# A change to a kernel

A Trainium2 kernel in Tile for eight cores. Each change is traced through the code before it is run; then its result is given, and at the end why.

## The inputs

From the reference program:

~~~python
kernel_name = 'mk_prb_d1_jaxref_r4_ac90a2'
_drawn_inputs = setup_float32
def setup_float32(seed: int=0):
    np.random.seed(seed)
    _w = jnp.asarray
    def _L0_attn_setup():
        import jax, jax.numpy as jnp
        import numpy as np
        EMBED_DIM = 256
        NUM_HEADS = 16
        HEAD_DIM = EMBED_DIM // NUM_HEADS
        B, T = (2, 512)
        key = jax.random.key(0)
        ks = jax.random.split(key, 7)
        s = 0.02
        return {'x': jax.random.normal(ks[0], (B, T, EMBED_DIM), dtype=jnp.float32), 'Wq': jax.random.normal(ks[1], (EMBED_DIM, EMBED_DIM), dtype=jnp.float32) * s, 'bq': jax.random.normal(ks[2], (EMBED_DIM,), dtype=jnp.float32) * s, 'Wkv': jax.random.normal(ks[3], (2 * HEAD_DIM, EMBED_DIM), dtype=jnp.float32) * s, 'bkv': jax.random.normal(ks[4], (2 * HEAD_DIM,), dtype=jnp.float32) * s, 'Wo': jax.random.normal(ks[5], (EMBED_DIM, EMBED_DIM), dtype=jnp.float32) * s, 'bo': jax.random.normal(ks[6], (EMBED_DIM,), dtype=jnp.float32) * s}
    _L0_attn_in = _L0_attn_setup()
    def _L0_ffn_setup():
        import jax, jax.numpy as jnp
        import numpy as np
        from jax import lax
        TOP_K = 1
        key = jax.random.key(0)
        ks = jax.random.split(key, 9)
        B, N, C = (4, 512, 256)
        E, L, R = (6, 100, 16)
        return {'feats': jax.random.normal(ks[0], (B, N, C), jnp.float32), 'A': jax.random.normal(ks[1], (E, L, R), jnp.float32) * 0.05, 'B': jax.random.normal(ks[2], (E, R, C), jnp.float32) * 0.05, 'w_gate': jax.random.normal(ks[3], (C, E), jnp.float32) * 0.02, 'wt_w': jax.random.normal(ks[4], (C, C), jnp.float32) * (1.0 / np.sqrt(C)), 'wt_b': jax.random.normal(ks[5], (C,), jnp.float32) * 0.01, 'wd_w': jax.random.normal(ks[6], (C, C), jnp.float32) * (1.0 / np.sqrt(C)), 'wd_b': jax.random.normal(ks[7], (C,), jnp.float32) * 0.01, 'scale': jnp.full((1,), 0.001, jnp.float32)}
    _L0_ffn_in = _L0_ffn_setup()
    _d = {'L0_attn_x': _L0_attn_in['x'], 'L0_attn_Wq': _L0_attn_in['Wq'], 'L0_attn_bq': _L0_attn_in['bq'], 'L0_attn_Wkv': _L0_attn_in['Wkv'], 'L0_attn_bkv': _L0_attn_in['bkv'], 'L0_attn_Wo': _L0_attn_in['Wo'], 'L0_attn_bo': _L0_attn_in['bo'], 'L0_ffn_A': _L0_ffn_in['A'], 'L0_ffn_B': _L0_ffn_in['B'], 'L0_ffn_w_gate': _L0_ffn_in['w_gate'], 'L0_ffn_wt_w': _L0_ffn_in['wt_w'], 'L0_ffn_wt_b': _L0_ffn_in['wt_b'], 'L0_ffn_wd_w': _L0_ffn_in['wd_w'], 'L0_ffn_wd_b': _L0_ffn_in['wd_b'], 'L0_ffn_scale': _L0_ffn_in['scale']}
    _x0 = _d['L0_attn_x']
    _d['L0_attn_x'] = jax.random.normal(jax.random.fold_in(jax.random.key(0), 1), (16, 512, 256), dtype=_x0.dtype)
    del _x0
    return _d
def setup_float32(seed=0):
    import zlib
    import numpy as np
    out = dict(_drawn_inputs(seed))
    spreads = {}
    factors = {'L0_attn_Wq': 8.0,
     'L0_attn_bq': 8.0,
     'L0_attn_Wkv': 8.0,
     'L0_attn_bkv': 8.0,
     'L0_attn_Wo': 8.0,
     'L0_attn_bo': 5.436,
     'L0_ffn_A': 8.0,
     'L0_ffn_B': 8.0,
     'L0_ffn_w_gate': 8.0,
     'L0_ffn_wt_w': 8.0,
     'L0_ffn_wt_b': 8.0,
     'L0_ffn_wd_w': 8.0,
     'L0_ffn_wd_b': 8.0}
    for name, (base, spread) in spreads.items():
        noise = np.random.default_rng([zlib.crc32(name.encode()), seed]).standard_normal(out[name].shape)
        drawn = base * np.exp(spread * noise) if base else spread * noise
        out[name] = jnp.asarray(drawn.astype(out[name].dtype))
    for name, factor in factors.items():
        out[name] = (out[name] * factor).astype(out[name].dtype)
    return out
def setup_inputs():
    return {k: jnp.asarray(v).astype(jnp.bfloat16) for k, v in setup_float32(0).items()}
~~~

## The kernel

This version passes the check below.

~~~python
from concourse import bass, mybir
from concourse.masks import make_identity
from concourse.kernels.custom_comms.mesh import tile_mesh_allgather_device
BF = mybir.dt.bfloat16
F32 = mybir.dt.float32
ALU = mybir.AluOpType
ACTF = mybir.ActivationFunctionType
AX = mybir.AxisListType
SHIFT = 60.0
BIG = float(2**19)
LOG_TINY = -103.97208
LOG_EPS = -15.942385
def input_shard_spec():
    return {"L0_attn_x": (("core_a", "core_b", "hbm"), None, None)}
def kernel(tc, ins, outs):
    nc = tc.nc
    out = outs[0]
    x = ins["L0_attn_x"]
    with (
        tc.sbuf_pool(name="const", bufs=1) as cp,
        tc.sbuf_pool(name="work", bufs=2) as wp,
        tc.sbuf_pool(name="probs", bufs=4) as pp,
        tc.psum_pool(name="psa", bufs=1) as psa,
        tc.psum_pool(name="psb", bufs=1) as psb,
        tc.psum_pool(name="po", bufs=1) as po,
        tc.psum_pool(name="pm", bufs=2) as pm,
        tc.manual_schedule(),
    ):
        xb = [cp.tile([128, 4, 256], BF, name=f"xb{b}") for b in range(2)]
        xv = [x[b].rearrange("(p t) c -> p t c", t=4) for b in range(2)]
        def load(eng, name, shape, src):
            t = cp.tile(shape, BF, name=name)
            eng.dma_start(t[:], src)
            return t
        nc.sync.dma_start(xb[0][:, 0:2], xv[0][:, 0:2])
        nc.scalar.dma_start(xb[0][:, 2:4], xv[0][:, 2:4])
        kp_ = lambda n: ins[n].rearrange("(k p) e -> p k e", p=128)
        row = lambda ap, n: ap.rearrange("(o c) -> o c", o=1).broadcast_to([n, ap.shape[0]])
        wq = load(nc.sync, "wq", [128, 2, 256], kp_("L0_attn_Wq"))
        wkv = load(nc.scalar, "wkv", [32, 256], ins["L0_attn_Wkv"][:, :])
        nc.scalar.preload_act_table_set("natural_log_exp_and_others")
        braw = cp.tile([32, 16], BF, name="braw")
        nc.sync.dma_start(braw[0:16, :], ins["L0_attn_bq"].rearrange("(h d) -> h d", d=16))
        nc.sync.dma_start(braw[16:17, :], ins["L0_attn_bkv"][0:16].rearrange("(o d) -> o d", o=1))
        bvb = load(nc.sync, "bvb", [128, 16], row(ins["L0_attn_bkv"][16:32], 128))
        At = load(nc.sync, "At", [100, 6, 16], ins["L0_ffn_A"].rearrange("e l r -> l e r"))
        Bt = load(nc.sync, "Bt", [96, 256], ins["L0_ffn_B"].rearrange("e r c -> (e r) c"))
        wt = load(nc.sync, "wt", [128, 2, 256], kp_("L0_ffn_wt_w"))
        wd = load(nc.sync, "wd", [128, 2, 256], kp_("L0_ffn_wd_w"))
        wo = load(nc.sync, "wo", [128, 2, 256], kp_("L0_attn_Wo"))
        scl = load(nc.sync, "scl", [128, 1], row(ins["L0_ffn_scale"], 128))
        wtb = load(nc.sync, "wtb", [128, 2], ins["L0_ffn_wt_b"].rearrange("(k p) -> p k", p=128))
        wdb = load(nc.sync, "wdb", [1, 256], row(ins["L0_ffn_wd_b"], 1))
        bob = load(nc.sync, "bob", [128, 256], row(ins["L0_attn_bo"], 128))
        nc.sync.dma_start(xb[1][:], xv[1])
        wg = load(nc.sync, "wg", [128, 2, 6], kp_("L0_ffn_w_gate"))
        ident = cp.tile([128, 128], BF, name="ident")
        make_identity(nc, ident[:])
        epsb = cp.tile([128, 1], F32, name="epsb")
        nc.vector.memset(epsb[:], 1e-5)
        wqT = cp.tile([128, 2, 16, 32], BF, name="wqT")
        nc.vector.memset(wqT[:], 0.0)
        wkT = cp.tile([128, 2, 4, 32], BF, name="wkT")
        nc.vector.memset(wkT[:], 0.0)
        bpad = cp.tile([32, 4, 32], BF, name="bpad")
        nc.gpsimd.memset(bpad[:], 0.0)
        nc.gpsimd.memset(bpad[:, :, 16:17], 1.0)
        nc.gpsimd.memset(bpad[0:16, :, 16:17], -4.0 * SHIFT)
        wvT = cp.tile([128, 2, 16], BF, name="wvT")
        vaug = [cp.tile([128, 4, 17], BF, name=f"vaug{b}") for b in range(2)]
        nc.vector.memset(vaug[0][:], 1.0)
        nc.vector.memset(vaug[1][:], 1.0)
        nc.gpsimd.tensor_copy(bpad[0:17, :, 0:16],
                              braw[0:17, :].rearrange("p (o d) -> p o d", o=1).broadcast_to([17, 4, 16]))
        bmask = cp.tile([96, 6], BF, name="bmask")
        nc.gpsimd.memset(bmask[:], 1.0)
        nc.gpsimd.affine_select(out=bmask[:], in_=bmask[:], compare_op=ALU.is_ge, fill=0.0, base=0,
                                pattern=[[-16, 6]], channel_multiplier=1)
        nc.gpsimd.affine_select(out=bmask[:], in_=bmask[:], compare_op=ALU.is_ge, fill=0.0, base=15,
                                pattern=[[16, 6]], channel_multiplier=-1)
        AI = cp.tile([128, 6, 100], BF, name="AI")
        nc.gpsimd.memset(AI[96:128], 1.0)
        nc.gpsimd.affine_select(out=AI[96:128], in_=AI[96:128], compare_op=ALU.is_equal, fill=0.0, base=0,
                                pattern=[[-1, 6], [0, 100]], channel_multiplier=1)
        nzm = cp.tile([120, 5], BF, name="nzm")
        nc.gpsimd.memset(nzm[:], 1.0)
        for e in range(6):
            nc.gpsimd.affine_select(out=nzm[:], in_=nzm[:], compare_op=ALU.not_equal, fill=0.0, base=-100 * e,
                                    pattern=[[120, 5]], channel_multiplier=1)
        GA = cp.tile([120, 5, 104], BF, name="GA")
        nc.gpsimd.memset(GA[:], 1.0)
        BW1 = cp.tile([128, 2, 104], BF, name="BW1")
        nc.gpsimd.memset(BW1[:], 0.0)
        e102 = cp.tile([1, 104], BF, name="e102")
        nc.gpsimd.memset(e102[:], 0.0)
        nc.gpsimd.memset(e102[:, 102:103], 1.0)
        zT = [cp.tile([128, 512], BF, name=f"zT{b}") for b in range(2)]
        ewt = cp.tile([128, 4, 6], F32, name="ewt")
        for e in range(6):
            nc.gpsimd.memset(ewt[:, :, e:e + 1], float(6 - e))
        mbs = cp.tile([128, 4, 8], BF, name="mbs")
        nc.gpsimd.memset(mbs[:], 0.0)
        def mt(shape, dt=F32):
            return pm.tile(shape, dt, name="m", tag="m")
        xn = [cp.tile([128, 4, 256], BF, name=f"xn{b}") for b in range(2)]
        xnT = [cp.tile([128, 2, 4, 128], BF, name=f"xnT{b}") for b in range(2)]
        lnst = [cp.tile([128, 4, 6], F32, name=f"lnst{b}") for b in range(2)]
        lnmv = [cp.tile([128, 4, 2], F32, name=f"lnmv{b}") for b in range(2)]
        lnr = [cp.tile([128, 2, 4], F32, name=f"lnr{b}") for b in range(2)]
        def ln_stats(b, t):
            nc.vector.bn_stats(lnst[b][:, t, :], xb[b][:, t, :])
            nc.vector.bn_aggr(lnmv[b][:, t, :], lnst[b][:, t, :])
        def ln_rstd(b, t0, t1):
            nc.scalar.activation(lnr[b][:, 0, t0:t1], lnmv[b][:, t0:t1, 1], ACTF.Ln, bias=epsb[:])
            nc.scalar.activation(lnr[b][:, 1, t0:t1], lnr[b][:, 0, t0:t1], ACTF.Exp, scale=-0.5)
        def ln_norm(b, t):
            nc.vector.tensor_scalar(xn[b][:, t, :], xb[b][:, t, :], lnmv[b][:, t, 0:1], lnr[b][:, 1, t:t + 1],
                                    ALU.subtract, ALU.mult)
        def ln_T(b, h, copy):
            tp = mt([128, 2, 2, 128], BF)
            for t in range(2):
                for k in range(2):
                    nc.tensor.transpose(tp[:, k, t, :], xn[b][:, 2 * h + t, k * 128:(k + 1) * 128], ident[:])
            copy(xnT[b][:, :, 2 * h:2 * h + 2, :], tp[:])
        bqT = cp.tile([128, 16], F32, name="bqT")
        bkT = cp.tile([128, 1], F32, name="bkT")
        tqk = {}
        def prep_q_mm():
            tq = tqk[0] = psa.tile([128, 2, 256], BF, name="tq", tag="sa")
            for k in range(2):
                for o in range(2):
                    nc.tensor.transpose(tq[:, k, o * 128:(o + 1) * 128], wq[:, o, k * 128:(k + 1) * 128], ident[:])
        def prep_q_ev():
            nc.scalar.activation(wqT[:, :, :, 0:16], tqk[0][:].rearrange("p k (h d) -> p k h d", d=16), ACTF.Copy,
                                 scale=0.25)
        def prep_kv_mm():
            tk = tqk[1] = psb.tile([128, 2, 32], BF, name="tk", tag="sb")
            for k in range(2):
                nc.tensor.transpose(tk[:, k, :], wkv[:, k * 128:(k + 1) * 128], ident[0:32, 0:32])
        def prep_kv_ev():
            tk = tqk[1]
            nc.vector.tensor_copy(wkT[:, :, :, 0:16],
                                  tk[:, :, 0:16].rearrange("p k (o d) -> p k o d", o=1).broadcast_to([128, 2, 4, 16]))
            nc.vector.tensor_copy(wvT[:], tk[:, :, 16:32])
        def prep_b():
            tb = po.tile([128, 32], BF, name="tb", tag="o")
            nc.tensor.transpose(tb[:], bpad[:].rearrange("p j d -> p (j d)"), ident[0:32, 0:32])
            nc.vector.tensor_scalar(bqT[:], tb[:, 0:16], 0.25, None, ALU.mult)
            nc.vector.tensor_copy(bkT[:], tb[:, 16:17])
        woT = cp.tile([128, 2, 256], BF, name="woT")
        wdTs = cp.tile([128, 2, 256], BF, name="wdTs")
        wtT = cp.tile([128, 2, 256], BF, name="wtT")
        sclf = cp.tile([128, 1], F32, name="sclf")
        def prep_T(dst, src, scale=None):
            t = mt([128, 2, 256], BF)
            for k in range(2):
                for o in range(2):
                    nc.tensor.transpose(t[:, k, o * 128:(o + 1) * 128], src[:, o, k * 128:(k + 1) * 128], ident[:])
            if scale is None:
                nc.vector.tensor_copy(dst[:], t[:])
            else:
                nc.vector.tensor_scalar(dst[:], t[:], scale, None, ALU.mult)
        AT = cp.tile([96, 100], BF, name="AT")
        BT = cp.tile([128, 2, 96], BF, name="BT")
        BW = cp.tile([104, 256], BF, name="BW")
        wdbs = cp.tile([1, 256], BF, name="wdbs")
        def prep_A():
            ta = mt([96, 100], BF)
            nc.tensor.transpose(ta[:], At[:].rearrange("l e r -> l (e r)"), ident[0:100, 0:100])
            nc.vector.tensor_copy(AT[:], ta[:])
            nc.gpsimd.tensor_tensor(AI[0:96], AT[:].rearrange("p (o l) -> p o l", o=1).broadcast_to([96, 6, 100]),
                                    bmask[:].rearrange("p (e o) -> p e o", o=1).broadcast_to([96, 6, 100]), ALU.mult)
        def prep_GA():
            tg = mt([120, 5, 102], BF)
            for i in range(5):
                nc.tensor.transpose(tg[:, i, :], AI[0:102].rearrange("p e l -> p (e l)")[:, i * 120:(i + 1) * 120],
                                    ident[0:102, 0:102])
            nc.vector.tensor_tensor(GA[:, :, 0:102], tg[:],
                                    nzm[:].rearrange("p (i o) -> p i o", o=1).broadcast_to([120, 5, 102]), ALU.mult)
        def prep_B():
            tb = mt([128, 2, 96], BF)
            for k in range(2):
                nc.tensor.transpose(tb[:, k, :], Bt[:, k * 128:(k + 1) * 128], ident[0:96, 0:96])
            nc.vector.tensor_copy(BT[:], tb[:])
        def prep_BW1():
            t = mt([128, 2, 96])
            for d in range(2):
                for c in range(2):
                    nc.tensor.matmul(t[:, d, :], wtT[:, c, d * 128:(d + 1) * 128], BT[:, c, :],
                                     start=c == 0, stop=c == 1)
            nc.vector.tensor_copy(BW1[:, :, 0:96], t[:])
            nc.gpsimd.tensor_copy(BW1[:, :, 96:102],
                                  wtb[:].rearrange("p (k o) -> p k o", o=1).broadcast_to([128, 2, 6]))
            nc.gpsimd.tensor_scalar(wdbs[:], wdb[:], sclf[0:1, :], None, ALU.mult)
        def prep_BW():
            t = mt([104, 256])
            for d in range(2):
                nc.tensor.matmul(t[:], BW1[:, d, :], wdTs[:, d, :], start=d == 0, stop=False)
            nc.tensor.matmul(t[:], e102[:], wdbs[:], start=False, stop=True)
            nc.vector.tensor_copy(BW[:], t[:])
        kT = [cp.tile([128, 4, 128], BF, name=f"kT{b}") for b in range(2)]
        def kproj(b, h, act):
            kp = mt([128, 2, 128])
            for k in range(2):
                nc.tensor.matmul(kp[:].rearrange("p a s -> p (a s)"), wkT[:, k].rearrange("p j d -> p (j d)"),
                                 xnT[b][:, k, 2 * h:2 * h + 2].rearrange("p a s -> p (a s)"), start=k == 0, stop=k == 1)
            if act:
                nc.scalar.activation(kT[b][:, 2 * h:2 * h + 2], kp[:], ACTF.Identity, bias=bkT[:])
            else:
                nc.vector.tensor_scalar(kT[b][:, 2 * h:2 * h + 2], kp[:], bkT[:], None, ALU.add)
        def vproj(b):
            vps = mt([128, 4, 16])
            for c in range(4):
                for k in range(2):
                    nc.tensor.matmul(vps[:, c, :], xnT[b][:, k, c, :], wvT[:, k, :], start=k == 0, stop=k == 1)
            nc.vector.tensor_tensor(vaug[b][:, :, 0:16], vps[:],
                                    bvb[:].rearrange("p (o d) -> p o d", o=1).broadcast_to([128, 4, 16]), ALU.add)
        qst = {}
        qps = {}
        def qmm(b, tau, half):
            if half == 0:
                qps[b, tau] = mt([128, 32, 4, 4])
            qp = qps[b, tau]
            for hq in (2 * half, 2 * half + 1):
                for k in range(2):
                    for j in range(4):
                        nc.tensor.matmul(qp[32 * j:32 * j + 32].rearrange("p gi t h -> p t gi h")[:, :, :, hq],
                                         wqT[:, k, 4 * hq + tau, :], xnT[b][:, k, :, 32 * j:32 * j + 32],
                                         start=k == 0, stop=k == 1)
        def qev(b, tau, h0, h1):
            if h0 == 0:
                qst[b, tau] = wp.tile([128, 512], BF, name="qs")
            qv = qps[b, tau][:].rearrange("p gi t h -> p (gi t) h")
            sv = qst[b, tau][:].rearrange("p (a h) -> p a h", h=4)
            bv = bqT[:].rearrange("p (o h t) -> p o h t", o=1, t=4)[:, :, :, tau]
            nc.vector.tensor_tensor(sv[:, :, h0:h1], qv[:, :, h0:h1], bv[:, :, h0:h1].broadcast_to([128, 128, h1 - h0]),
                                    ALU.add)
        rzall = cp.tile([128, 2, 4, 16], F32, name="rzall")
        outsb = cp.tile([128, 8, 256], BF, name="outsb")
        r1 = cp.tile([128, 8, 256], F32, name="r1")
        gb = cp.tile([128, 4, 256], F32, name="gb")
        obs, ons, chs = {}, {}, {}
        def scores(unit, wide):
            pool, tag, n = (psa, "sa", 3) if wide else (psb, "sb", 2)
            s = pool.tile([128, n, 512], F32, name=tag, tag=tag)
            for i, (b, tau, c, j) in enumerate(unit):
                nc.tensor.matmul(s[:, i, :], kT[b][32 * j:32 * j + 32, c, :], qst[b, tau][32 * j:32 * j + 32, :],
                                 start=True, stop=True)
            p = pp.tile([128, n, 512], BF, name="p" + tag, tag="p" + tag)
            m = len(unit)
            nc.scalar.activation(p[:, 0:m], s[:, 0:m], ACTF.Exp)
            return [(sl, p, i) for i, sl in enumerate(unit)]
        def pv(sl, p, i):
            b, tau, c, j = sl
            first = c == 0 and j == 0
            if first:
                obs[b, tau] = po.tile([128, 16, 17], F32, name="ob", tag="o")
            ob = obs[b, tau]
            for g in range(4):
                nc.tensor.matmul(ob[:, 4 * j + g, :], p[:, i, g * 128:(g + 1) * 128], vaug[b][:, c, :],
                                 start=first and g == 0, stop=c == 3, skip_group_check=True)
        def norm(b, tau):
            ob = obs[b, tau]
            rz = rzall[:, b, tau, :]
            nc.vector.reciprocal(rz, ob[:, :, 16])
            on = wp.tile([128, 16, 16], BF, name="on")
            nc.vector.tensor_tensor(on[:], ob[:, :, 0:16],
                                    rz.rearrange("p (h o) -> p h o", o=1).broadcast_to([128, 16, 16]), ALU.mult)
            ons[b, tau] = on
        def chainT(b, tau):
            on = ons[b, tau]
            tp = mt([128, 2, 128], BF)
            for k in range(2):
                nc.tensor.transpose(tp[:, k, :], on[:].rearrange("p h d -> p (h d)")[:, k * 128:(k + 1) * 128], ident[:])
            oT = wp.tile([128, 2, 128], BF, name="oT")
            nc.vector.tensor_copy(oT[:], tp[:])
            chs[b, tau] = oT
        def chainO(b, tau):
            oT = chs[b, tau]
            ap_ = mt([128, 512])
            for k in range(2):
                nc.tensor.matmul(ap_[:, 0:256], oT[:, k, :], woT[:, k, :], start=k == 0, stop=k == 1)
            dst = r1 if b == 0 else outsb
            nc.vector.tensor_tensor(dst[:, b * 4 + tau, :], ap_[:, 0:256], r1[:, b * 4 + tau, :], ALU.add)
        def resid(b, t):
            i8 = b * 4 + t
            nc.gpsimd.tensor_tensor(r1[:, i8, :], xb[b][:, t, :], xn[b][:, t, :], ALU.add)
            nc.gpsimd.tensor_tensor(r1[:, i8, :], r1[:, i8, :], bob[:], ALU.add)
        def fin0(t):
            nc.gpsimd.tensor_tensor(outsb[:, t, :], r1[:, t, :], gb[:, t, :], ALU.add)
        rzf = cp.tile([128, 8], F32, name="rzf")
        pf = [cp.tile([120, 5, 4, 128], BF, name=f"pf{b}") for b in range(2)]
        GT = [cp.tile([104, 4, 128], BF, name=f"GT{b}") for b in range(2)]
        bc6 = lambda ap: ap.rearrange("p (t o) -> p t o", o=1).broadcast_to([128, 4, 6])
        def ffn_zT(b):
            z = mt([96, 512])
            for k in range(2):
                nc.tensor.matmul(z[:], BT[:, k, :], xnT[b][:, k].rearrange("p a s -> p (a s)"),
                                 start=k == 0, stop=k == 1)
            nc.vector.tensor_copy(zT[b][0:96, :], z[:])
        def ffn_gate1(b):
            gl = mt([128, 4, 6])
            for t in range(4):
                for k in range(2):
                    nc.tensor.matmul(gl[:, t, :], xnT[b][:, k, t, :], wg[:, k, :], start=k == 0, stop=k == 1)
            m1 = wp.tile([128, 4], F32, name="m1")
            nc.vector.tensor_reduce(m1[:], gl[:], AX.X, ALU.max)
            eq = wp.tile([128, 4, 6], F32, name="eq")
            nc.vector.tensor_tensor(eq[:], gl[:], bc6(m1[:]), ALU.is_ge)
            nc.vector.tensor_tensor(eq[:], eq[:], ewt[:], ALU.mult)
            m2 = wp.tile([128, 4], F32, name="m2")
            nc.vector.tensor_reduce(m2[:], eq[:], AX.X, ALU.max)
            nc.vector.tensor_tensor(eq[:], eq[:], bc6(m2[:]), ALU.is_equal)
            nc.vector.tensor_scalar(mbs[:, :, 0:6], eq[:], 1.0, BIG, ALU.subtract, ALU.mult)
        def ffn_gate2(b):
            mtp = mt([8, 4, 128], BF)
            for t in range(4):
                nc.tensor.transpose(mtp[:, t, :], mbs[:, t, :], ident[:])
            nc.vector.tensor_copy(zT[b][96:104, :], mtp[:].rearrange("p t s -> p (t s)"))
        AIf = AI[0:102].rearrange("p e l -> p (e l)")
        def ffn_scores(b, part):
            i0, n, pool, tag = ((0, 3, psa, "sa"), (3, 2, psb, "sb"))[part]
            s = pool.tile([128, n, 512], F32, name=tag, tag=tag)
            for ii in range(n):
                i = i0 + ii
                nc.tensor.matmul(s[0:120, ii, :], AIf[:, i * 120:(i + 1) * 120], zT[b][0:102, :],
                                 start=True, stop=True)
            nc.scalar.activation(pf[b][:, i0:i0 + n], s[0:120, 0:n, :].rearrange("p i (a s) -> p i a s", a=4),
                                 ACTF.Exp, scale=1.0 / 16.0)
        gns = {}
        def ffn_G(b):
            g = mt([128, 4, 104])
            for t in range(4):
                for i in range(5):
                    nc.tensor.matmul(g[:, t, :], pf[b][:, i, t, :], GA[:, i, :], start=i == 0, stop=i == 4)
            rz = rzf[:, 4 * b:4 * b + 4]
            nc.vector.reciprocal(rz, g[:, :, 102])
            gn = wp.tile([128, 4, 104], BF, name="gn")
            nc.vector.tensor_tensor(gn[:], g[:], rz.rearrange("p (t o) -> p t o", o=1).broadcast_to([128, 4, 104]),
                                    ALU.mult)
            gns[b] = gn
        def ffn_GT(b):
            gt = mt([104, 4, 128], BF)
            for t in range(4):
                nc.tensor.transpose(gt[:, t, :], gns[b][:, t, :], ident[:])
            nc.vector.tensor_copy(GT[b][:], gt[:])
        def ffn_out(b, t):
            i8 = b * 4 + t
            u = mt([128, 256])
            for k in range(2):
                nc.tensor.matmul(u[:], xnT[b][:, k, t, :], wdTs[:, k, :], start=k == 0, stop=False)
            nc.tensor.matmul(u[:], GT[b][0:103, t, :], BW[0:103, :], start=False, stop=True)
            a = wp.tile([128, 256], F32, name="a")
            nc.vector.tensor_scalar(a[:], u[:], LOG_TINY, LOG_EPS - LOG_TINY, ALU.is_lt, ALU.mult)
            g = gb[:, t, :] if b == 0 else wp.tile([128, 256], F32, name="g")[:]
            nc.vector.scalar_tensor_tensor(g, u[:], LOG_TINY, a[:], ALU.max, ALU.add)
            if b == 1:
                nc.gpsimd.tensor_tensor(r1[:, i8, :], r1[:, i8, :], g, ALU.add)
        prep_q_mm()
        prep_kv_mm()
        for t in range(4):
            ln_stats(0, t)
            if t % 2:
                ln_rstd(0, t - 1, t + 1)
        prep_q_ev()
        for h in range(2):
            ln_norm(0, 2 * h)
            ln_norm(0, 2 * h + 1)
            if h == 0:
                prep_kv_ev()
            ln_T(0, h, nc.scalar.copy if h == 0 else nc.vector.tensor_copy)
        prep_b()
        kproj(0, 0, True)
        qmm(0, 0, 0)
        qev(0, 0, 0, 2)
        qmm(0, 0, 1)
        qev(0, 0, 2, 4)
        H = {}
        def at(b, u, *fns):
            H.setdefault((b, u), []).extend(fns)
        def wd_prep():
            nc.vector.tensor_copy(sclf[:], scl[:])
            prep_T(wdTs, wd, sclf[:])
        L = lambda f, *a: (lambda: f(*a))
        cp_v = nc.vector.tensor_copy
        def q_at(b, u, tau, bb=None):
            bb = b if bb is None else bb
            at(b, u, L(qmm, bb, tau, 0))
            at(b, u + 1, L(qmm, bb, tau, 1), L(qev, bb, tau, 0, 4))
        at(0, 0, L(kproj, 0, 1, False), L(vproj, 0))
        at(0, 1, prep_A, prep_B)
        at(0, 2, prep_GA)
        q_at(0, 3, 1)
        at(0, 5, L(prep_T, wtT, wt))
        at(0, 6, L(prep_T, woT, wo))
        at(0, 7, wd_prep)
        at(0, 8, prep_BW1, *[L(resid, 0, t) for t in range(4)])
        q_at(0, 9, 2)
        at(0, 10, L(ln_stats, 1, 0), L(ln_stats, 1, 1))
        at(0, 11, prep_BW, L(ffn_gate1, 0), L(ln_stats, 1, 2), L(ln_stats, 1, 3), L(ln_rstd, 1, 0, 4))
        at(0, 12, L(ffn_zT, 0))
        at(0, 13, L(ffn_gate2, 0), L(ln_norm, 1, 0), L(ln_norm, 1, 1))
        q_at(0, 15, 3)
        at(0, 14, L(ln_norm, 1, 2), L(ln_norm, 1, 3))
        at(0, 17, L(ln_T, 1, 0, cp_v))
        at(0, 18, L(ln_T, 1, 1, cp_v))
        at(0, 19, L(kproj, 1, 0, False), L(kproj, 1, 1, False))
        at(0, 20, L(vproj, 1), *[L(resid, 1, t) for t in range(4)])
        at(0, 21, L(ffn_scores, 0, 0), L(ffn_scores, 0, 1))
        q_at(0, 22, 0, 1)
        at(0, 24, L(ffn_G, 0))
        at(1, 0, L(ffn_GT, 0))
        at(1, 1, L(ffn_gate1, 1))
        at(1, 2, L(ffn_out, 0, 0))
        q_at(1, 3, 1)
        at(1, 4, L(ffn_gate2, 1))
        at(1, 5, L(ffn_out, 0, 1))
        at(1, 6, L(ffn_zT, 1))
        at(1, 7, L(ffn_out, 0, 2))
        at(1, 8, L(ffn_out, 0, 3), *[L(fin0, t) for t in range(4)])
        q_at(1, 9, 2)
        at(1, 11, L(ffn_scores, 1, 0), L(ffn_scores, 1, 1))
        at(1, 13, L(ffn_G, 1))
        q_at(1, 15, 3)
        at(1, 17, L(ffn_GT, 1))
        at(1, 18, L(ffn_out, 1, 0))
        at(1, 20, L(ffn_out, 1, 1))
        at(1, 22, L(ffn_out, 1, 2))
        at(1, 23, L(ffn_out, 1, 3))
        LAG = 2
        pending = []
        later = []
        gu = 0
        for b in range(2):
            slots = [(b, tau, c, j) for tau in range(4) for c in range(4) for j in range(4)]
            u = 0
            while slots:
                n = (3, 2)[u % 2]
                unit, slots = slots[:n], slots[n:]
                new = scores(unit, u % 2 == 0)
                held = None
                while pending and pending[0][0] <= gu - LAG:
                    sl = pending[0][1]
                    if held and sl[:2] != held:
                        break
                    pv(*pending.pop(0)[1:])
                    if sl[2] == 3 and sl[3] == 3:
                        held = sl[:2]
                        norm(*held)
                        later.append([1, L(chainT, *held)])
                        later.append([2, L(chainO, *held)])
                for f in H.get((b, u), []):
                    f()
                for it in later:
                    if it[0] == 0:
                        it[1]()
                    it[0] -= 1
                later = [it for it in later if it[0] >= 0]
                pending += [(gu, *e) for e in new]
                u += 1
                gu += 1
        while pending:
            pv(*pending.pop(0)[1:])
        norm(1, 3)
        chainT(1, 3)
        chainO(1, 3)
        every = cp.tile([128, 8, 2048], BF, name="every")
        tile_mesh_allgather_device(tc, every[:], outsb[:].rearrange("p a c -> p (a c)"), "R P F -> S P R F",
                                   replica_groups=[list(range(8))])
        for r in range(8):
            eng = (nc.sync, nc.scalar)[r % 2]
            eng.dma_start(out[2 * r:2 * r + 2].rearrange("b (p t) c -> p b t c", t=4),
                          every[:, r, :].rearrange("p (b t c) -> p b t c", b=2, t=4))
~~~

## The check

Each version is built for the chip and then run in the instruction-level simulator with its race detector on. The run must end, and the outputs must be finite and agree with the reference within bounds. A version can fail by a data race, a semaphore race, a deadlock, NaN or inf, wrong values, a read of memory that it has not written, or a refusal by the build. The simulator fills memory that was never written with NaN and refuses most reads of bytes that still belong to an earlier tile. Tile gives a tile its slot at its first write; tiles of one tag take their slots in the order in which the code first writes them, while other ready work may be reordered; a deadlock over slots is found when the kernel is built.

## Change 1, to the kernel above

~~~diff
--- before.py
+++ after.py
@@ -10,6 +10,7 @@
 BIG = float(2**19)
 LOG_TINY = -103.97208
 LOG_EPS = -15.942385
+COLS_PER_SLOT = 440.0
 def input_shard_spec():
     return {"L0_attn_x": (("core_a", "core_b", "hbm"), None, None)}
 def kernel(tc, ins, outs):
@@ -54,6 +55,23 @@
         bob = load(nc.sync, "bob", [128, 256], row(ins["L0_attn_bo"], 128))
         nc.sync.dma_start(xb[1][:], xv[1])
         wg = load(nc.sync, "wg", [128, 2, 6], kp_("L0_ffn_w_gate"))
+        wz = cp.tile([128, 512], BF, name="wz")
+        nc.vector.memset(wz[:], 0.0)
+        load_cols = [0.0]
+        def free(ap):
+            n = 1
+            for d in ap.shape[1:]:
+                n *= d
+            return n
+        def mm(o, lhsT, rhs, **kw):
+            load_cols[0] += free(rhs) * lhsT.shape[0] / 128
+            nc.tensor.matmul(o, lhsT, rhs, **kw)
+        def tr(o, i, idn):
+            load_cols[0] += i.shape[0] * i.shape[0] / 128
+            nc.tensor.transpose(o, i, idn)
+        def keep_warm(o, n):
+            for _ in range(n):
+                mm(o, wz[:, 0:128], wz[:], start=True, stop=True)
         ident = cp.tile([128, 128], BF, name="ident")
         make_identity(nc, ident[:])
         epsb = cp.tile([128, 1], F32, name="epsb")
@@ -120,7 +138,7 @@
             tp = mt([128, 2, 2, 128], BF)
             for t in range(2):
                 for k in range(2):
-                    nc.tensor.transpose(tp[:, k, t, :], xn[b][:, 2 * h + t, k * 128:(k + 1) * 128], ident[:])
+                    tr(tp[:, k, t, :], xn[b][:, 2 * h + t, k * 128:(k + 1) * 128], ident[:])
             copy(xnT[b][:, :, 2 * h:2 * h + 2, :], tp[:])
         bqT = cp.tile([128, 16], F32, name="bqT")
         bkT = cp.tile([128, 1], F32, name="bkT")
@@ -129,22 +147,22 @@
             tq = tqk[0] = psa.tile([128, 2, 256], BF, name="tq", tag="sa")
             for k in range(2):
                 for o in range(2):
-                    nc.tensor.transpose(tq[:, k, o * 128:(o + 1) * 128], wq[:, o, k * 128:(k + 1) * 128], ident[:])
+                    tr(tq[:, k, o * 128:(o + 1) * 128], wq[:, o, k * 128:(k + 1) * 128], ident[:])
         def prep_q_ev():
             nc.scalar.activation(wqT[:, :, :, 0:16], tqk[0][:].rearrange("p k (h d) -> p k h d", d=16), ACTF.Copy,
                                  scale=0.25)
         def prep_kv_mm():
             tk = tqk[1] = psb.tile([128, 2, 32], BF, name="tk", tag="sb")
             for k in range(2):
-                nc.tensor.transpose(tk[:, k, :], wkv[:, k * 128:(k + 1) * 128], ident[0:32, 0:32])
+                tr(tk[:, k, :], wkv[:, k * 128:(k + 1) * 128], ident[0:32, 0:32])
         def prep_kv_ev():
             tk = tqk[1]
             nc.vector.tensor_copy(wkT[:, :, :, 0:16],
                                   tk[:, :, 0:16].rearrange("p k (o d) -> p k o d", o=1).broadcast_to([128, 2, 4, 16]))
             nc.vector.tensor_copy(wvT[:], tk[:, :, 16:32])
         def prep_b():
-            tb = po.tile([128, 32], BF, name="tb", tag="o")
-            nc.tensor.transpose(tb[:], bpad[:].rearrange("p j d -> p (j d)"), ident[0:32, 0:32])
+            tb = psb.tile([128, 32], BF, name="tb", tag="sb")
+            tr(tb[:], bpad[:].rearrange("p j d -> p (j d)"), ident[0:32, 0:32])
             nc.vector.tensor_scalar(bqT[:], tb[:, 0:16], 0.25, None, ALU.mult)
             nc.vector.tensor_copy(bkT[:], tb[:, 16:17])
         woT = cp.tile([128, 2, 256], BF, name="woT")
@@ -155,7 +173,7 @@
             t = mt([128, 2, 256], BF)
             for k in range(2):
                 for o in range(2):
-                    nc.tensor.transpose(t[:, k, o * 128:(o + 1) * 128], src[:, o, k * 128:(k + 1) * 128], ident[:])
+                    tr(t[:, k, o * 128:(o + 1) * 128], src[:, o, k * 128:(k + 1) * 128], ident[:])
             if scale is None:
                 nc.vector.tensor_copy(dst[:], t[:])
             else:
@@ -166,27 +184,27 @@
         wdbs = cp.tile([1, 256], BF, name="wdbs")
         def prep_A():
             ta = mt([96, 100], BF)
-            nc.tensor.transpose(ta[:], At[:].rearrange("l e r -> l (e r)"), ident[0:100, 0:100])
+            tr(ta[:], At[:].rearrange("l e r -> l (e r)"), ident[0:100, 0:100])
             nc.vector.tensor_copy(AT[:], ta[:])
             nc.gpsimd.tensor_tensor(AI[0:96], AT[:].rearrange("p (o l) -> p o l", o=1).broadcast_to([96, 6, 100]),
                                     bmask[:].rearrange("p (e o) -> p e o", o=1).broadcast_to([96, 6, 100]), ALU.mult)
         def prep_GA():
             tg = mt([120, 5, 102], BF)
             for i in range(5):
-                nc.tensor.transpose(tg[:, i, :], AI[0:102].rearrange("p e l -> p (e l)")[:, i * 120:(i + 1) * 120],
+                tr(tg[:, i, :], AI[0:102].rearrange("p e l -> p (e l)")[:, i * 120:(i + 1) * 120],
                                     ident[0:102, 0:102])
             nc.vector.tensor_tensor(GA[:, :, 0:102], tg[:],
                                     nzm[:].rearrange("p (i o) -> p i o", o=1).broadcast_to([120, 5, 102]), ALU.mult)
         def prep_B():
             tb = mt([128, 2, 96], BF)
             for k in range(2):
-                nc.tensor.transpose(tb[:, k, :], Bt[:, k * 128:(k + 1) * 128], ident[0:96, 0:96])
+                tr(tb[:, k, :], Bt[:, k * 128:(k + 1) * 128], ident[0:96, 0:96])
             nc.vector.tensor_copy(BT[:], tb[:])
         def prep_BW1():
             t = mt([128, 2, 96])
             for d in range(2):
                 for c in range(2):
-                    nc.tensor.matmul(t[:, d, :], wtT[:, c, d * 128:(d + 1) * 128], BT[:, c, :],
+                    mm(t[:, d, :], wtT[:, c, d * 128:(d + 1) * 128], BT[:, c, :],
                                      start=c == 0, stop=c == 1)
             nc.vector.tensor_copy(BW1[:, :, 0:96], t[:])
             nc.gpsimd.tensor_copy(BW1[:, :, 96:102],
@@ -195,14 +213,14 @@
         def prep_BW():
             t = mt([104, 256])
             for d in range(2):
-                nc.tensor.matmul(t[:], BW1[:, d, :], wdTs[:, d, :], start=d == 0, stop=False)
-            nc.tensor.matmul(t[:], e102[:], wdbs[:], start=False, stop=True)
+                mm(t[:], BW1[:, d, :], wdTs[:, d, :], start=d == 0, stop=False)
+            mm(t[:], e102[:], wdbs[:], start=False, stop=True)
             nc.vector.tensor_copy(BW[:], t[:])
         kT = [cp.tile([128, 4, 128], BF, name=f"kT{b}") for b in range(2)]
         def kproj(b, h, act):
             kp = mt([128, 2, 128])
             for k in range(2):
-                nc.tensor.matmul(kp[:].rearrange("p a s -> p (a s)"), wkT[:, k].rearrange("p j d -> p (j d)"),
+                mm(kp[:].rearrange("p a s -> p (a s)"), wkT[:, k].rearrange("p j d -> p (j d)"),
                                  xnT[b][:, k, 2 * h:2 * h + 2].rearrange("p a s -> p (a s)"), start=k == 0, stop=k == 1)
             if act:
                 nc.scalar.activation(kT[b][:, 2 * h:2 * h + 2], kp[:], ACTF.Identity, bias=bkT[:])
@@ -212,7 +230,7 @@
             vps = mt([128, 4, 16])
             for c in range(4):
                 for k in range(2):
-                    nc.tensor.matmul(vps[:, c, :], xnT[b][:, k, c, :], wvT[:, k, :], start=k == 0, stop=k == 1)
+                    mm(vps[:, c, :], xnT[b][:, k, c, :], wvT[:, k, :], start=k == 0, stop=k == 1)
             nc.vector.tensor_tensor(vaug[b][:, :, 0:16], vps[:],
                                     bvb[:].rearrange("p (o d) -> p o d", o=1).broadcast_to([128, 4, 16]), ALU.add)
         qst = {}
@@ -224,7 +242,7 @@
             for hq in (2 * half, 2 * half + 1):
                 for k in range(2):
                     for j in range(4):
-                        nc.tensor.matmul(qp[32 * j:32 * j + 32].rearrange("p gi t h -> p t gi h")[:, :, :, hq],
+                        mm(qp[32 * j:32 * j + 32].rearrange("p gi t h -> p t gi h")[:, :, :, hq],
                                          wqT[:, k, 4 * hq + tau, :], xnT[b][:, k, :, 32 * j:32 * j + 32],
                                          start=k == 0, stop=k == 1)
         def qev(b, tau, h0, h1):
@@ -240,11 +258,19 @@
         r1 = cp.tile([128, 8, 256], F32, name="r1")
         gb = cp.tile([128, 4, 256], F32, name="gb")
         obs, ons, chs = {}, {}, {}
+        budget = [0.0, 0.0]
         def scores(unit, wide):
             pool, tag, n = (psa, "sa", 3) if wide else (psb, "sb", 2)
             s = pool.tile([128, n, 512], F32, name=tag, tag=tag)
+            budget[0] = max(budget[0] + budget[1] - load_cols[0], -900.0)
+            load_cols[0] = 0.0
+            budget[1] = COLS_PER_SLOT * len(unit)
+            while budget[0] >= 256:
+                keep_warm(s[:, 0, :], 1)
+                budget[0] -= 512
+                load_cols[0] -= 512
             for i, (b, tau, c, j) in enumerate(unit):
-                nc.tensor.matmul(s[:, i, :], kT[b][32 * j:32 * j + 32, c, :], qst[b, tau][32 * j:32 * j + 32, :],
+                mm(s[:, i, :], kT[b][32 * j:32 * j + 32, c, :], qst[b, tau][32 * j:32 * j + 32, :],
                                  start=True, stop=True)
             p = pp.tile([128, n, 512], BF, name="p" + tag, tag="p" + tag)
             m = len(unit)
@@ -257,7 +283,7 @@
                 obs[b, tau] = po.tile([128, 16, 17], F32, name="ob", tag="o")
             ob = obs[b, tau]
             for g in range(4):
-                nc.tensor.matmul(ob[:, 4 * j + g, :], p[:, i, g * 128:(g + 1) * 128], vaug[b][:, c, :],
+                mm(ob[:, 4 * j + g, :], p[:, i, g * 128:(g + 1) * 128], vaug[b][:, c, :],
                                  start=first and g == 0, stop=c == 3, skip_group_check=True)
         def norm(b, tau):
             ob = obs[b, tau]
@@ -271,7 +297,7 @@
             on = ons[b, tau]
             tp = mt([128, 2, 128], BF)
             for k in range(2):
-                nc.tensor.transpose(tp[:, k, :], on[:].rearrange("p h d -> p (h d)")[:, k * 128:(k + 1) * 128], ident[:])
+                tr(tp[:, k, :], on[:].rearrange("p h d -> p (h d)")[:, k * 128:(k + 1) * 128], ident[:])
             oT = wp.tile([128, 2, 128], BF, name="oT")
             nc.vector.tensor_copy(oT[:], tp[:])
             chs[b, tau] = oT
@@ -279,7 +305,7 @@
             oT = chs[b, tau]
             ap_ = mt([128, 512])
             for k in range(2):
-                nc.tensor.matmul(ap_[:, 0:256], oT[:, k, :], woT[:, k, :], start=k == 0, stop=k == 1)
+                mm(ap_[:, 0:256], oT[:, k, :], woT[:, k, :], start=k == 0, stop=k == 1)
             dst = r1 if b == 0 else outsb
             nc.vector.tensor_tensor(dst[:, b * 4 + tau, :], ap_[:, 0:256], r1[:, b * 4 + tau, :], ALU.add)
         def resid(b, t):
@@ -295,14 +321,14 @@
         def ffn_zT(b):
             z = mt([96, 512])
             for k in range(2):
-                nc.tensor.matmul(z[:], BT[:, k, :], xnT[b][:, k].rearrange("p a s -> p (a s)"),
+                mm(z[:], BT[:, k, :], xnT[b][:, k].rearrange("p a s -> p (a s)"),
                                  start=k == 0, stop=k == 1)
             nc.vector.tensor_copy(zT[b][0:96, :], z[:])
         def ffn_gate1(b):
             gl = mt([128, 4, 6])
             for t in range(4):
                 for k in range(2):
-                    nc.tensor.matmul(gl[:, t, :], xnT[b][:, k, t, :], wg[:, k, :], start=k == 0, stop=k == 1)
+                    mm(gl[:, t, :], xnT[b][:, k, t, :], wg[:, k, :], start=k == 0, stop=k == 1)
             m1 = wp.tile([128, 4], F32, name="m1")
             nc.vector.tensor_reduce(m1[:], gl[:], AX.X, ALU.max)
             eq = wp.tile([128, 4, 6], F32, name="eq")
@@ -315,7 +341,7 @@
         def ffn_gate2(b):
             mtp = mt([8, 4, 128], BF)
             for t in range(4):
-                nc.tensor.transpose(mtp[:, t, :], mbs[:, t, :], ident[:])
+                tr(mtp[:, t, :], mbs[:, t, :], ident[:])
             nc.vector.tensor_copy(zT[b][96:104, :], mtp[:].rearrange("p t s -> p (t s)"))
         AIf = AI[0:102].rearrange("p e l -> p (e l)")
         def ffn_scores(b, part):
@@ -323,7 +349,7 @@
             s = pool.tile([128, n, 512], F32, name=tag, tag=tag)
             for ii in range(n):
                 i = i0 + ii
-                nc.tensor.matmul(s[0:120, ii, :], AIf[:, i * 120:(i + 1) * 120], zT[b][0:102, :],
+                mm(s[0:120, ii, :], AIf[:, i * 120:(i + 1) * 120], zT[b][0:102, :],
                                  start=True, stop=True)
             nc.scalar.activation(pf[b][:, i0:i0 + n], s[0:120, 0:n, :].rearrange("p i (a s) -> p i a s", a=4),
                                  ACTF.Exp, scale=1.0 / 16.0)
@@ -332,7 +358,7 @@
             g = mt([128, 4, 104])
             for t in range(4):
                 for i in range(5):
-                    nc.tensor.matmul(g[:, t, :], pf[b][:, i, t, :], GA[:, i, :], start=i == 0, stop=i == 4)
+                    mm(g[:, t, :], pf[b][:, i, t, :], GA[:, i, :], start=i == 0, stop=i == 4)
             rz = rzf[:, 4 * b:4 * b + 4]
             nc.vector.reciprocal(rz, g[:, :, 102])
             gn = wp.tile([128, 4, 104], BF, name="gn")
@@ -342,22 +368,25 @@
         def ffn_GT(b):
             gt = mt([104, 4, 128], BF)
             for t in range(4):
-                nc.tensor.transpose(gt[:, t, :], gns[b][:, t, :], ident[:])
+                tr(gt[:, t, :], gns[b][:, t, :], ident[:])
             nc.vector.tensor_copy(GT[b][:], gt[:])
         def ffn_out(b, t):
             i8 = b * 4 + t
             u = mt([128, 256])
             for k in range(2):
-                nc.tensor.matmul(u[:], xnT[b][:, k, t, :], wdTs[:, k, :], start=k == 0, stop=False)
-            nc.tensor.matmul(u[:], GT[b][0:103, t, :], BW[0:103, :], start=False, stop=True)
+                mm(u[:], xnT[b][:, k, t, :], wdTs[:, k, :], start=k == 0, stop=False)
+            mm(u[:], GT[b][0:103, t, :], BW[0:103, :], start=False, stop=True)
             a = wp.tile([128, 256], F32, name="a")
             nc.vector.tensor_scalar(a[:], u[:], LOG_TINY, LOG_EPS - LOG_TINY, ALU.is_lt, ALU.mult)
             g = gb[:, t, :] if b == 0 else wp.tile([128, 256], F32, name="g")[:]
             nc.vector.scalar_tensor_tensor(g, u[:], LOG_TINY, a[:], ALU.max, ALU.add)
             if b == 1:
                 nc.gpsimd.tensor_tensor(r1[:, i8, :], r1[:, i8, :], g, ALU.add)
+        wu = po.tile([128, 512], F32, name="wu", tag="o")
+        keep_warm(wu[:], 5)
         prep_q_mm()
         prep_kv_mm()
+        keep_warm(wu[:], 3)
         for t in range(4):
             ln_stats(0, t)
             if t % 2:
@@ -396,8 +425,11 @@
         at(0, 7, wd_prep)
         at(0, 8, prep_BW1, *[L(resid, 0, t) for t in range(4)])
         q_at(0, 9, 2)
-        at(0, 10, L(ln_stats, 1, 0), L(ln_stats, 1, 1))
-        at(0, 11, prep_BW, L(ffn_gate1, 0), L(ln_stats, 1, 2), L(ln_stats, 1, 3), L(ln_rstd, 1, 0, 4))
+        at(0, 10)
+        at(0, 8, L(ln_stats, 1, 0), L(ln_stats, 1, 1))
+        at(0, 9, L(ln_stats, 1, 2), L(ln_stats, 1, 3))
+        at(0, 11, prep_BW, L(ffn_gate1, 0))
+        at(0, 12, L(ln_rstd, 1, 0, 4))
         at(0, 12, L(ffn_zT, 0))
         at(0, 13, L(ffn_gate2, 0), L(ln_norm, 1, 0), L(ln_norm, 1, 1))
         q_at(0, 15, 3)
~~~

### Trace

**1. Hunks in order.**
- `COLS_PER_SLOT = 440.0`: module constant.
- New `wz` [128,512] BF in `cp`, VectorE memset; Python counter `load_cols`; helpers `free`, `mm`, `tr`, `keep_warm`.
- Many `nc.tensor.transpose`/`matmul` calls become `tr`/`mm` with the same arguments.
- `prep_b`: `tb` moves from pool `po` tag "o" to `psb` tag "sb".
- `scores`: `budget` arithmetic, and zero matmuls into `s[:, 0, :]` ahead of the real ones.
- `wu` [128,512] F32 in `po` tag "o"; 5 then 3 zero matmuls into it around the two prep matmul groups.
- Table: `ln_stats(1,·)` moves from units 10/11 to 8/9, and `ln_rstd(1,0,4)` from 11 to 12.

**2. Do the wrappers keep the instructions?** `mm(o, lhsT, rhs, **kw)` ends in `nc.tensor.matmul(o, lhsT, rhs, **kw)`; the call sites keep `start`, `stop` and, in `pv`, `skip_group_check=True`. `tr(o, i, idn)` passes its three operands in order. `free(rhs)` reads `ap.shape[1:]`; for the strided `xnT[b][:, k, :, 32*j:32*j+32]` that is 4*32 = 128. The existing `row` lambda already uses `ap.shape[0]`. The counts are Python floats and reach no instruction operand. No later local named `mm`, `tr`, `free` or `wz` shadows these names in the printed code.

**3. Who writes `wz`?** `nc.vector.memset(wz[:], 0.0)` covers all 512 columns of 128 partitions, before any `keep_warm` in program order. Tile derives the VectorE-to-TensorE wait. Operands: stationary [128,128] BF, moving [128,512] BF, output 512 fp32 = 2048 bytes, exactly one bank, as the Trainium skill's PSUM page requires of one matmul. SBUF grows by 1024 bytes per partition; the largest tile, `every`, is 32 KiB and the probability buffers are 4*(3+2) = 20 KiB, so this growth is small.

**4. PSUM bank total.** `psa` 3, `psb` 2, `po` 1, `pm` 2: eight banks. `wu` is 2048 bytes in the tag whose `ob` is 16*17*4 = 1088 bytes, padded to a bank already. `tb` is 64 bytes in a two-bank slot. The total remains eight.

**5. Can the "sb" slot deadlock?** First writes in order: `tk` in `prep_kv_mm`, `tb` in `prep_b`, then unit 1's scores. `tk`'s last reader is the `wvT` copy in `prep_kv_ev`, emitted at h == 0. TensorE reaches `prep_b` after both `ln_T` calls. VectorE order: stats, two norms, `prep_kv_ev`, two norms, the second `ln_T` copy, then the `tb` readers. The `tk` copies need only the `wkv` transposes, which precede `ln_T` on TensorE. The `tb` transpose therefore waits for something that does not wait for it. Unit 1 waits for `bqT` and `bkT`, issued before `scores` starts. No cycle forms.

**6. Can the "o" slot deadlock or carry stale state?** `wu` is first written by the five warm matmuls and last by the three after `prep_kv_mm`; it has no reader, so its release depends on those eight TensorE instructions alone. The next "o" tile is `ob` for (0,0), first written at gu = 2 with LAG 2. All eight are earlier on TensorE, whose matmuls complete in program order by the skill's TensorE page.

Does `wu` leave accumulate bits that spoil `ob`? The first `pv` matmul has `start=first and g == 0`; its output is 128 partitions, so it clears the bits over the bank in all four quadrants. The remaining fifteen head groups find clear bits and overwrite at c = 0, then add for c = 1..3. Slots run c outer, j inner, and `pending` pops in order, so the clear is first. Every column of `ob` is written before `norm` reads it.

**7. Zero matmuls in `scores`.** First trip: `load_cols` includes eight warm matmuls, 4096 columns, plus preparation, so `budget[0]` becomes -900 and no warm matmul is made; `budget[1]` = 3*440 = 1320. At unit 1, three score matmuls cost 3*512*32/128 = 384, plus the unit 0 hooks; the difference is added to -900. In a middle trip with three slots of scores and three of `pv`, real load is about 3*(128+68) = 588 plus hooks, leaving about 700, which without the carried deficit would allow "one or two" warm matmuls. Each iteration subtracts 512, so `while budget[0] >= 256` ends. `load_cols[0] -= 512` cancels exactly what `mm` added.

Do the zeros survive? The real matmul into `s[:, 0, :]` has `start=True` and writes all 512 columns and 128 partitions, later on the same engine, so it replaces them. The last unit of a batch, u = 25 with one slot, still writes index 0. Exp reads `s[:, 0:m]` only afterwards.

**8. Row tiles in one bank.** The skill's PSUM page says TensorE writes from different row tiles into one bank and quadrant can collide. The warm matmul has K = 128; the real one has K = 32 at row group j. Could these overlap? Distinct row tiles run together because their row groups are disjoint; a K = 128 matmul occupies all four groups, row group j among them, so the later one has no free rows to run beside it. Real slots with differing j go to separate banks i. `prep_BW` shows the same mix, K = 128 followed by K = 1 into one bank, with addition depending on it. Warm matmuls among themselves share one position. Reuse of bank 0 by the next unit of that tag is held by Exp's release.

**9. Slot first write.** Where a warm matmul is made, the first write of `s` is a zero matmul instead of a score. It occurs at the same place in tag order, after the previous unit's Exp in emission. The `ffn_scores` tiles on "sa"/"sb" keep their relative order. Nothing new waits on a later instruction.

**10. Moved LayerNorm work.** `ln_stats(1,0..1)` at unit 8, `(1,2..3)` at 9, `ln_rstd(1,0,4)` at 12, `ln_norm(1,0)` at 13. All four `lnmv` rows precede the Ln, and the Exp result precedes the norm. `xb[1]` is loaded in the prologue and Tile waits on that DMA. Nothing here uses `pm`, so the order of tag "m" is unchanged. `at(0, 10)` extends by nothing; `q_at(0, 9, 2)` still supplies unit 10. Ln and Exp share the preloaded set.

**11. Weighing.** The riskiest new access is any zero write that `scores` makes into the live score bank, closed by `start=True, stop=True` on the full-width score matmul that follows in TensorE order. The reused "o" bank is closed by `start=first and g == 0`. No fault was found on the printed lines; the remaining risk is how strictly the simulator treats mixed row tiles. The forecast is a pass.

Verdict before the run: it passes the check (chance of passing: 91 in 100).

### Result

The version passed the check.

## Why change 1 passed

A near version read memory that it had not written, or went out of bounds:

~~~text
concourse.bass_interp.WorkerFailure: Worker process crashed during simulation: 1 (exit code 1), 2 (exit code 1), 3 (exit code 1), 4 (exit code 1), 5 (exit code 1), 6 (exit code 1), 7 (exit code 1), 8 (exit code 1)
Worker 1 raised RuntimeError: Attempt to read data for sbuf tensor lnmv1_215 (id: 48) accessed memory that's partially uninitialized
(The other workers' errors are in this exception's `raised`, and on stderr.)
~~~

From that version to this one:

~~~diff
--- before.py
+++ after.py
@@ -427,4 +427,5 @@
         q_at(0, 9, 2)
         at(0, 10)
+        at(0, 8, L(ln_stats, 1, 0), L(ln_stats, 1, 1))
         at(0, 9, L(ln_stats, 1, 2), L(ln_stats, 1, 3))
         at(0, 11, prep_BW, L(ffn_gate1, 0))
~~~

The easiest break was the moved LayerNorm work for batch 1. `ln_rstd(1, 0, 4)` runs at unit 12, where its first activation reads `lnmv[b][:, t0:t1, 1]`, all four rows at once, so every row must have been written by then. `ln_stats` writes one row per call, through `nc.vector.bn_aggr(lnmv[b][:, t, :], ...)`.

The change schedules rows 0 and 1 with `at(0, 8, L(ln_stats, 1, 0), L(ln_stats, 1, 1))` and rows 2 and 3 at unit 9. Both come before the Ln at unit 12 and the first `ln_norm(1, 0)` at unit 13.

The near version lacks only the unit 8 line, while the old registration at unit 10 is already the empty `at(0, 10)`. Rows 0 and 1 of `lnmv1` then have no writer, and the message reports `lnmv1_215` as "partially uninitialized": two rows written, two not. The reader is likely the Ln in `ln_rstd`, since it is emitted before `ln_norm`; the message does not name the instruction. The rule, from the message and the check, is that a read like this one, of bytes nobody wrote, is refused.

Any zero matmul that `scores` made would be safe in value because the score matmul with `start=True` rewrites the whole of `s[:, 0, :]` before Exp.

The trace in hindsight. The forecast was right. Step 10 decided it: it placed all four `lnmv` rows before the Ln, which is the point where the near version failed. Recounting gives 732 columns left in step 7's middle trip (1320 - 588), hence one zero matmul without carry, within its "one or two"; with the carry, which starts at -900, `budget[0]` never reaches 256 and `scores` makes none. Step 8's argument that a K = 128 matmul leaves "no free rows" is an inference from the row-group description; the pass does not test it, since no zero matmul is made in `scores` here, and chip behaviour is not run. Steps 5 and 6 are borne out as to slots: the build found no deadlock.

To carry over. When scheduled calls that each write one row of a tile are moved between table entries, check that every row is still registered, and ahead of the call that reads the whole range: at an earlier unit, or earlier in the list of the same unit, as rows 2 and 3 stood at unit 11 before this change.
